# A change to a kernel

A Trainium2 kernel in raw Bass. Each change is traced through the code before it is run; then its result is given, and at the end why.

## The inputs

The reference program's inputs, by name, type and shape:

~~~text
L0_attn_x: float32 [2, 1024, 128]
L0_attn_Wq: float32 [1024, 128]
L0_attn_Wk: float32 [1024, 128]
L0_attn_Wv: float32 [1024, 128]
L0_attn_Wo: float32 [128, 1024]
L0_ffn_weight: float32 [128, 128]
L0_ffn_bias: float32 [128]
L0_ffn_delta_w: float32 [128, 4]
L0_ffn_delta_act: float32 [1]
L1_attn_W_qkv: float32 [128, 384]
L1_attn_b_qkv: float32 [384]
L1_attn_W_proj: float32 [128, 128]
L1_attn_b_proj: float32 [128]
L1_ffn_gate_w: float32 [16, 128]
L1_ffn_Wg: float32 [16, 512, 128]
L1_ffn_Wu: float32 [16, 512, 128]
L1_ffn_Wd: float32 [16, 128, 512]
L1_ffn_Sg: float32 [256, 128]
L1_ffn_Su: float32 [256, 128]
L1_ffn_Sd: float32 [128, 256]
~~~

## The kernel

This version passes the check below. Parts that the changes do not touch are left out, as marked.

~~~python
from contextlib import ExitStack
import numpy as np
import concourse.bass as bass
from concourse import mybir
P = 128
ALU = mybir.AluOpType
ACT = mybir.ActivationFunctionType
AX = mybir.AxisListType.X
F32 = mybir.dt.float32
F32R = mybir.dt.float32r
BF16 = mybir.dt.bfloat16
I32 = mybir.dt.int32
F16 = mybir.dt.float16
HOST_BF16 = mybir.dt.np(BF16)
BATCH, SEQ, D = 2, 1024, 128
TOK = BATCH * SEQ
NT = TOK // P
BT = SEQ // P
BANK = 512
# ... lines 20 to 31 left out
        self.eng, self.sem, self.n = eng, sem, 0
# ... lines 33 to 42 left out
    def wait_normed(self, eng, k, count=4):
        mine = [q for q in range(k + 1) if (q in self.by_vector) == (k in self.by_vector)]
        eng.wait_ge(self.normed_v if k in self.by_vector else self.normed, 4 * len(mine) - 4 + count)
# ... lines 46 to 50 left out
def norm_stats(dve, g, s, k, source=None):
    for t in quarter(k):
        of = g.X[:, t, :] if source is None else source[:, (t % 4) * D:(t % 4 + 1) * D]
# ... lines 54 to 57 left out
def norm_root(act, g, s, k):
    of = slice(4 * k, 4 * k + 4)
    act.wait_ge(s.moments, 4 * k + 4)
    act.activation(g.dev[:, of], g.moments[:, of, 1], ACT.Sqrt, bias=g.eps[:, 0:1]).then_inc(s.dev, 1)
def norm_inverse(dve, g, s, k):
    of = slice(4 * k, 4 * k + 4)
# ... lines 64 to 68 left out
def norm_apply(act, g, s, k, out):
    act.wait_ge(s.shift, k + 1)
    for t in quarter(k):
        act.activation(out[:, t, 0:D], g.X[:, t, :], ACT.Identity, bias=g.shift[:, t:t + 1],
                       scale=g.rdev[:, t:t + 1]).then_inc(s.normed, 1)
# ... lines 74 to 86 left out
def quantize_begin(dve, chain, src, dst, small, nblk, factor):
    amax, scale, rscale = small[:, 0, 0:nblk], small[:, 1, 0:nblk], small[:, 2, 0:nblk]
# ... lines 89 to 105 left out
class QuantFfn:
    def __init__(self, g, sem, name, after, norm_by_vector, next_banks):
        self.g, self.after, self.next_banks = g, after, next_banks
        self.norm, self.next = NormSems(sem, name + "n", norm_by_vector), NormSems(sem, name + "o", (3,))
        (self.chained, self.quanted, self.turned, self.yt, self.mapped, self.updated) = (
            sem(name + "_" + x) for x in "chained quanted turned yt mapped updated".split())
# ... lines 112 to 136 left out
    def turn(self, pe, k):
# ... lines 138 to 141 left out
        for j in range(4):
            at = (k % 2 * 4 + j) * P
            mm = pe.transpose(g.ps[4 + k % 2][:, j * P:(j + 1) * P], g.YN[k // 2][:, at:at + P], g.ident[:, :])
        mm.then_inc(self.turned, 1)
    def keep(self, act, k):
        g = self.g
        act.wait_ge(self.turned, k + 1)
        act.activation(g.XT[:, k * BANK:(k + 1) * BANK], g.ps[4 + k % 2], ACT.Copy).then_inc(self.yt, 1)
    def map(self, pe, k):
        g = self.g
        pe.wait_ge(self.yt, k + 1)
        for j in range(4):
            at = k * BANK + j * P
            mm = pe.matmul(g.ps[6 + k % 2][:, j * D:(j + 1) * D], g.XT[:, at:at + P], g.WQT[:, :], start=False, stop=True,
                           skip_group_check=True)
        mm.then_inc(self.mapped, 1)
    def update(self, act, k):
        act.wait_ge(self.mapped, k + 1)
        act.wait_ge(self.next.stats, 4 * k + 4)
# ... lines 161 to 164 left out
    def next_apply_vector(self, dve, k):
        dve.wait_ge(self.updated, k + 1)
        norm_apply_vector(dve, self.g, self.next, k, self.after)
    def next_turn(self, pe, k):
        if k >= 2:
            pe.wait_ge(self.next.xt, k - 1)
        norm_turn(pe, self.g, self.next, k, self.after, self.g.ps[self.next_banks + k % 2])
    def next_keep(self, act, k):
        norm_keep(act, self.g, self.next, k, self.g.ps[self.next_banks + k % 2])
E1 = 16
H0, DH0 = 16, 64
# ... lines 176 to 201 stand in the diff
def stage_front(nc, g, sem):
    f1, f2 = QuantFfn(g, sem, "ffn0", g.XN, (), 4), QuantFfn(g, sem, "ffn1", g.XNS, (1,), 0)
    y = Shared()
    (y.small, y.ident, y.x0, y.x1, y.consts, y.factors, y.bias, y.chained, y.wq, y.turned, y.wqt, y.logits, y.table) = (
# ... lines 206 to 216 stand in the diff
        OT = sb("OT", [P, PAIRS, TOK])
        WO = sb("WO", [P, PAIRS, D])
        W = sb("Wqkv", [P, 3, P])
        K, Q = sb("K", [P, 2, SEQ]), sb("Q", [P, 2, SEQ])
# ... lines 221 to 229 stand in the diff
        O = g.psum[:, 4 * BANK:6 * BANK]
        J = [g.ps[6], g.ps[7]]
        OUT = [g.psum[:, 2 * b * BANK:2 * (b + 1) * BANK] for b in range(2)]
        row = [slice(0, DH0), slice(DH0, P)]
        w_dram = g.i["c_Wqkv0"]
        last = 2 * PAIRS - 1
        g.qtmp, g.YN = (PR[6][:, :, :].rearrange("p h n -> p (h n)"),
                        [PR[7 + h][:, :, :].rearrange("p h n -> p (h n)") for h in range(2)])
# ... lines 238 to 240 left out
        def heads_out(p, b, at=0, end=SEQ):
            if isinstance(p, int):
                return OT[:, p, b * SEQ + at:b * SEQ + end]
            return OT[:, bass.ds(p, 1), b * SEQ + at:b * SEQ + end].rearrange("p o n -> p (o n)")
        def span(body):
            def run(eng):
                body(0, True)
                with eng.Fori(1, PAIRS - 1) as p:
                    body(p, True)
                body(PAIRS - 1, False)
            return run
        def slot(p, k):
            for n in (2 * k, 2 * k + 1):
                yield 2 * p + n // NU, n // NU, n % NU
        def unit_done(eng, s, u):
            if DIAGS[u]:
# ... lines 257 to 280 stand in the diff
                def next_weights(p):
# ... lines 282 to 308 stand in the diff
                sp.dma_start(W[:, :, :], w_dram[0].rearrange("d (k f) -> d k f", k=3)).then_inc(z.w, 16)
                sp.dma_start(WO[:, :, :], g.i["c_Wo"]).then_inc(z.wo, 16)
                for into, name in g.constants:
                    sp.dma_start(into, g.i[name]).then_inc(y.consts, 16)
# ... lines 313 to 331 stand in the diff
                        for s, b, u in slot(p, k):
                            if DIAGS[u]:
                                mask(s, u)
                        for s, b, u in slot(p, k):
                            add_up(pool, s, b, u, 1, z.summedB)
                pool.memset(g.ones[:, :], 1.0).then_inc(z.ones, 1)
                span(pair)(pool)
            @block.scalar
            def _(act):
# ... lines 341 to 347 stand in the diff
                                   scale=SCALE0 / CLAMP).then_inc(z.clamped, 1)
                def exponent(s, u):
# ... lines 350 to 356 stand in the diff
                    for k in range(SLOTS):
                        for s, b, u in slot(p, k):
# ... lines 359 to 369 stand in the diff
                        half = slice(k % 2 * BANK, (k % 2 + 1) * BANK)
                        into, done = ((Q[:, 0, half], z.query), (K[:, 0, half], z.key),
                                      (V[:, 0, 4 * (k % 2):4 * (k % 2) + 4, :].rearrange("p t f -> p (t f)"), z.value))[k // 2]
                        act.activation(into, J[k % 2], ACT.Copy).then_inc(done, 1)
                for into, name in ((W0, "L0_ffn_weight"), (wfactor, "L0_ffn_delta_w")):
                    act.dma_start(into[:, :], g.i[name]).then_inc(y.small, 16)
                act.dma_start(g.afactor[:, :], g.i["L0_ffn_delta_act"].partition_broadcast(P)).then_inc(y.small, 16)
# ... lines 377 to 380 left out
                act.activation(wfactor[:, :], wfactor[:, :], ACT.Tanh, scale=4.0).then_inc(y.factors, 1)
                act.activation(g.afactor[:, :], g.afactor[:, :], ACT.Tanh, scale=4.0).then_inc(y.factors, 1)
                act.wait_ge(y.factors, 2)
                act.activation(wfactor[:, :], wfactor[:, :], ACT.Exp, scale=0.5 * LN2).then_inc(y.factors, 1)
                act.activation(g.afactor[:, :], g.afactor[:, :], ACT.Exp, scale=0.5 * LN2).then_inc(y.factors, 1)
# ... lines 386 to 390 left out
                act.activation(g.bias4[:, :], g.bias4[:, :], ACT.Copy, scale=0.5).then_inc(y.bias, 1)
# ... lines 392 to 421 left out
                def residual(b):
                    act.wait_ge(z.summed, b + 1)
                    for j in range(2):
                        act.wait_ge(f2.norm.stats, 8 * b + 4 * j + 4)
                        act.activation(f2.flat(2 * b + j), OUT[b][:, j * BANK:(j + 1) * BANK], ACT.Copy).then_inc(z.added, 1)
# ... lines 427 to 429 left out
                act.wait_ge(z.added, 1)
# ... lines 431 to 436 left out
                act.wait_ge(z.added, 4)
# ... lines 438 to 460 left out
            def _(dve):
                def projected(s, b, k):
                    dve.wait_ge(z.projected, 6 * s + k + 1)
                    half = slice(k % 2 * BANK, (k % 2 + 1) * BANK)
                    if k < 2:
                        dve.tensor_copy(Q[:, b, half], J[k % 2]).then_inc(z.query, 1)
                    elif k < 4:
                        dve.tensor_copy(K[:, b, half], J[k % 2]).then_inc(z.key, 1)
# ... lines 469 to 506 stand in the diff
                    quantize_begin(dve, chain, W0[:, :], WQ[:, :], wsmall, NBLK, wfactor[:, :])
                    quantize_steps(dve, chain, WQ[:, :], wtmp[:, :])
                    quantize_round(dve, chain, WQ[:, :], wtmp[:, :])
                    quantize_scale(dve, WQ[:, :], wsmall, 0, NBLK).then_inc(y.wq, 1)
                dve.memset(g.eps[:, :], EPS).then_inc(y.wqt, 1)
                weights()
# ... lines 513 to 520 left out
                dve.wait_ge(y.turned, 1)
# ... lines 522 to 530 left out
                for k in range(2):
                    norm_inverse(dve, g, f1.next, k)
                f1.quant(dve, 1, "round")
                f1.quant(dve, 1, "scale")
                for k in (2, 3):
                    f1.next_stats(dve, k)
                for k in (2, 3):
# ... lines 538 to 546 stand in the diff
                    dve.wait_ge(z.summed, b + 1)
                    for k in (2 * b, 2 * b + 1):
                        norm_stats(dve, g, f2.norm, k, OUT[b][:, k % 2 * BANK:(k % 2 + 1) * BANK])
                summed_stats(0)
                for k in range(2):
                    norm_inverse(dve, g, f2.norm, k)
                dve.wait_ge(z.added, 2)
                norm_apply_vector(dve, g, f2.norm, 1, g.XN)
                dve.wait_ge(z.multiplied, 2 * NU * PAIRS)
                for phase in ("begin", "steps", "round", "scale"):
# ... lines 557 to 562 left out
                f2.quant(dve, 1, "begin")
                for k in range(2):
                    norm_inverse(dve, g, f2.next, k)
                f2.quant(dve, 1, "steps")
                f2.quant(dve, 1, "round")
                f2.quant(dve, 1, "scale")
                for k in (2, 3):
                    f2.next_stats(dve, k)
                for k in (2, 3):
                    norm_inverse(dve, g, f2.next, k)
# ... lines 573 to 652 stand in the diff
                            pe.matmul(OUT[b][:, j * BANK:(j + 1) * BANK], g.ident[:, :], f2.flat(2 * b + j), start=True,
                                      stop=False, skip_group_check=True)
# ... lines 655 to 661 stand in the diff
                def logits(k):
                    if k == 0:
                        pe.wait_ge(z.added, 4)
                        pe.wait_ge(y.consts, 16 * len(g.constants) + 32)
                    pe.wait_ge(f2.next.xt, k + 1)
                    for t in quarter(k):
                        mm = pe.matmul(g.ps[2][:, t * E1:(t + 1) * E1], g.XT[:, t * P:(t + 1) * P], g.gate[:, :],
# ... lines 669 to 672 left out
                pe.transpose(g.ps[7][:, 0:D], WQ[:, :], g.ident[:, :]).then_inc(y.turned, 1)
                pe.wait_ge(y.wqt, 2)
                pe.wait_ge(y.bias, 1)
                pe.wait_ge(z.ones, 1)
# ... lines 677 to 687 left out
                    f1.next_turn(pe, k)
                for k in (2, 3):
                    pe.wait_ge(f1.next.xt, k - 1)
                    f1.turn(pe, k)
                for k in (2, 3):
                    f1.map(pe, k)
# ... lines 694 to 714 stand in the diff
                for k in range(2):
                    f2.turn(pe, k)
                for k in range(2):
                    f2.map(pe, k)
                stir(pe, g, 0, g.XT[:, 0:BANK], 3)
                pe.wait_ge(z.added, 4)
                for k in (2, 3):
                    f2.begin_map(pe, k)
                stir(pe, g, 0, g.XT[:, 0:BANK], 4)
# ... lines 724 to 736 left out
INNER = 4 * D
SHARED = 2 * D
ROW = D + E1
NCH = P // E1
CW = TOK // NCH
HALF = INNER // 2
KB = INNER // P
SEARCH_STEPS, DIGIT = 15, 2
TRIES = 2 ** DIGIT - 1
MULTIPLES, SIGN = np.array([1, 3, 2]), np.int64(-2 ** 31)
# ... lines 747 to 750 left out
PART = E1 // QUARTERS
def stage_experts(nc, g, sem, n, final, prepared):
# ... lines 753 to 758 left out
     z.scaled, z.compared) = (
# ... lines 760 to 767 left out
    z.spread, z.indexed = sem(f"{n}_spread"), sem(f"{n}_indexed")
# ... lines 769 to 771 left out
    z.masked, z.copied, z.copied2, z.written = (sem(n + "_" + x) for x in "masked copied copied2 written".split())
    z.resummed, z.table, z.kept, z.acted, z.odd = (sem(n + "_" + x) for x in "resummed table kept acted odd".split())
    rows_dram = nc.dram_tensor(f"{n}_rows_dram", [TOK, ROW], F32).ap()
    sums = [nc.dram_tensor(f"{n}_{x}_dram", [TOK, D], F32).ap() for x in ("sum", "spare")]
# ... lines 776 to 779 left out
    with ExitStack() as tmp:
        def sb(name, shape, dt=F32):
            return tmp.enter_context(nc.sbuf_tensor(f"{n}_{name}", shape, dt))
        XNS, same, lower, units, moves, iota, tokid, SGU, SD = (
            g.XNS, g.same, g.lower, g.units, g.moves, g.iota, g.tokid, g.SGU, g.SD)
# ... lines 785 to 815 left out
        def totals(i):
            return ps[2 + i % 2][:, CW:CW + (TRIES + 1 if i == 0 else TRIES)]
        lists = [ps[f % 2][0:A16 * PART, 0:A16 * PART] for f in range(QUARTERS)]
        with nc.Block() as block:
# ... lines 820 to 881 left out
            def _(act):
# ... lines 883 to 896 left out
                def shared_half(k):
                    act.wait_ge(z.shareddown, k + 1)
                    act.activation(g.XB[:, 4 * k:4 * k + 4, :].rearrange("p t d -> p (t d)"), ps[k % 2], ACT.Copy,
                                   scale=0.5).then_inc(z.sharedhalf, 1)
# ... lines 901 to 945 left out
            def _(dve):
# ... lines 947 to 950 left out
                for k in range(TRIES):
                    value = int(MULTIPLES[k]) << (DIGIT * (SEARCH_STEPS - 1))
                    last = dve.memset(cand[:, k:k + 1], value if k < TRIES - 1 else value - 2 ** 31)
# ... lines 954 to 970 left out
                for i in range(SEARCH_STEPS):
                    dve.wait_ge(z.stepped, i + 1)
                    for k in range(TRIES - 1):
                        last = dve.tensor_scalar(junk[:, k, :], S2[:, :], cand[:, k:k + 1].bitcast(F32), 0.0, ALU.is_ge,
# ... lines 975 to 977 left out
                    if i == 0:
                        last = dve.tensor_scalar(junk[:, TRIES, :], S2[:, :], 2.0, 0.0, ALU.is_ge, ALU.add,
# ... lines 980 to 1011 left out
                def index(f):
                    dve.wait_ge(z.spread, f + 1)
                    dve.tensor_copy(IDX[:, PART * f:PART * (f + 1), :].rearrange("p e k -> p (e k)"),
                                    spreads[f]).then_inc(z.indexed, 1)
                row = "p q e c -> p q (e c)"
                def places(some):
                    turned = ps[2][:, 0:CW].rearrange("p (q e c) -> p q e c", q=2, c=NCH)
# ... lines 1019 to 1021 left out
                def as_float(first, end):
                    for F, I in ((FA, PA), (FB, PB)):
                        last = dve.tensor_copy(F[:, :, first:end, :, :],
# ... lines 1025 to 1028 left out
                for f in range(QUARTERS):
# ... lines 1030 to 1035 left out
                    of = "p c (a e) -> p c a e"
                    spread = bcast(iota[:, :].rearrange("p (a e) -> p a e", e=PART).unsqueeze(1), wide)
# ... lines 1038 to 1068 left out
                def mask(piece):
                    half, k = piece % 4, piece // 4
# ... lines 1071 to 1098 left out
            def _(pe):
# ... lines 1100 to 1136 left out
                def lifted(i):
                    pe.matmul(totals(i), g.half[:, :], g.offset[:, 0:TRIES + (i == 0)], start=True, stop=False,
                              skip_group_check=True)
# ... lines 1140 to 1182 left out
                def spread(f):
                    pe.wait_ge(z.listcopied, f + 1)
                    for h in range(A16 // 2):
                        mm = pe.matmul(spreads[f], g.spread[0:A16 * PART, h, :], LS[:, f, :, 2 * h:2 * h + 2],
                                       start=(h == 0), stop=(h == A16 // 2 - 1))
                    mm.then_inc(z.spread, 1)
# ... lines 1189 to 1267 left out
UNITS = 2 * BT
HALVES = 2 * STEPS1
KROWS = 9 * DH1
PARTS = 3
PROWS = PARTS * DH1
BROWS = PARTS * 2 * BT
MROW = KROWS + BROWS
KALL = MROW + 2
STACKS = 2
MPARTS = 2
MPRODUCTS = MPARTS * MPARTS * DH1
MROWS = MPRODUCTS + MPARTS * 2 * BT
# ... lines 1280 to 1283 left out
PRS = 4
# ... lines 1285 to 1307 left out
    banks, earlier, latest, singles = {}, {}, {}, 0
# ... lines 1309 to 1318 left out
    return banks, earlier, [latest[h][1] for h in range(4)]
def stage_alibi_attention(nc, g, sem):
    s_, last_norm = NormSems(sem, "at1n", (0, 2)), NormSems(sem, "at1o", (0, 1, 3))
    y, z = Shared(), Shared()
    (y.bscaled, y.projected, y.vdone, y.varea, y.high, y.rest, y.mid, y.split, y.table) = (
        sem("at1p_" + x) for x in "bscaled projected vdone varea high rest mid split table".split())
    (z.factors, z.vzero, z.vready, z.factored, z.maxed, z.reduced, z.halves,
     z.mready, z.mturned, z.mhigh, z.msplit, z.mrows, z.scored, z.exped, z.multiplied, z.taken,
     z.oturned, z.inverted, z.normed, z.yturned, z.yt, z.yt_last, z.out, z.biased, z.added, z.logits, z.table) = (
# ... lines 1328 to 1334 left out
    with ExitStack() as tmp:
        def sb(name, shape, dt=F32):
            return tmp.enter_context(nc.sbuf_tensor("at1_" + name, shape, dt))
        W, bq, bv, WP, HB = g.W1, g.bq, g.bv, g.WP, g.HB
        F = g.XB[:, :, :].rearrange("p (b t) d -> p b (t d)", b=2)
        SPL = sb("SPL", [P, 4, PARTS, SEQ], BF16)
        V = sb("V", [P, NT, D])
        Y = sb("Y", [P, NT, D])
        KS, QS = sb("KS", [P, STACKS, 4, SEQ], BF16), sb("QS", [P, STACKS, 4, SEQ], BF16)
        KM, QM = sb("KM", [P, STACKS, 2, SEQ], BF16), sb("QM", [P, STACKS, 2, SEQ], BF16)
        FAC = sb("FAC", [P, H1, P])
        VG = sb("VG", [P, 2, BT, 4, 32])
        PR = sb("PR", [P, PRS, 4, BANK])
# ... lines 1348 to 1352 left out
        PJ, V_BANKS = [2, 4, 2, 0], [6, 7, 4, 4]
        O = ps[4]
        banks, earlier, wide_last = ring_banks(ring_order())
# ... lines 1356 to 1379 left out
        def max_part_rows(eng, s, sides, done, skip=()):
# ... lines 1381 to 1537 left out
                def take(hs):
                    act.wait_ge(z.multiplied, BT * (hs + 1))
                    wait(act, z.oturned, hs - 1)
                    act.activation(OTS[:, hs % 2, :], O[:, :], ACT.Copy).then_inc(z.taken, 1)
# ... lines 1542 to 1690 left out
                def project(n):
                    side, b = n % 2, n // 2
                    pe.wait_ge(s_.xt, 2 * b + 2)
                    if n == 2:
                        pe.wait_ge(y.rest, 1)
                    for j in range(2):
                        mm = pe.matmul(ps[PJ[n] + j][:, :], W[:, side * D:(side + 1) * D],
                                       g.XT[:, b * SEQ + j * BANK:b * SEQ + (j + 1) * BANK], start=True, stop=True)
                    mm.then_inc(y.projected, 1)
# ... lines 1700 to 1751 left out
                def multiply(gu):
                    s, t, half, J = place(gu)
                    if gu == 0:
                        pe.wait_ge(y.varea, NT // 4)
                    if gu % UNITS == 0:
                        pe.wait_ge(z.vready, s + 1)
                    if J == 0:
                        wait(pe, z.taken, gu // BT)
                    if is_diagonal(gu):
                        pe.wait_ge(z.factored, diagonals(gu))
                    else:
                        pe.wait_ge(z.exped, 2 * gu + 2)
                    for h in range(4):
                        mm = pe.matmul(O[32 * h:32 * h + 32, :], VG[:, s % 2, J, h, :], PR[:, gu % PRS, h, :],
                                       start=(J == 0), stop=(J == BT - 1), skip_group_check=True)
                    mm.then_inc(z.multiplied, 1)
# ... lines 1768 to 1870 left out
def build(nc, i, out):
    with ExitStack() as ctx:
        def sb(name, shape, dt=F32):
            return ctx.enter_context(nc.sbuf_tensor(name, shape, dt))
        held = []
        def sem(name):
            held.append(nc.alloc_semaphore(name))
# ... lines 1878 to 1884 left out
        g.X, g.XN, g.XB = (sb(x, [P, NT, D]) for x in ("X", "XN", "XB"))
        g.XT = sb("XT", [P, TOK])
        g.XNS = sb("XNS", [P, NT, D + E1])
        g.gate = sb("gate", [P, E1])
        g.same, g.lower = sb("same", [P, P], BF16), sb("lower", [P, P], BF16)
        g.half, g.offset = sb("half", [P, P], BF16), sb("offset", [P, TRIES + 1], BF16)
# ... lines 1891 to 1893 left out
        g.own, g.spread = sb("own", [P, PART]), sb("spread", [P, A16 // 2, P], F16)
# ... lines 1895 to 1907 left out
        g.psum = ctx.enter_context(nc.psum_tensor("psum", [P, 8 * BANK], F32))
# ... lines 1909 to 1930 left out
    same = expert[:, None] == expert[None, :]
    a["c_same"] = same.astype(HOST_BF16)
    a["c_lower"] = (same & (chunk[:, None] < chunk[None, :])).astype(HOST_BF16)
    unit = 2 ** (DIGIT * np.arange(SEARCH_STEPS - 1, -1, -1))
# ... lines 1935 to 2003 left out
~~~

## The check

Each version is built for the chip and then run in the instruction-level simulator with its race detector on. The run must end, and the outputs must be finite and agree with the reference within bounds. A version can fail by a data race, a semaphore race, a deadlock, NaN or inf, wrong values, a read of memory that it has not written, or a refusal by the build. The simulator fills memory that was never written with NaN and refuses most reads of bytes that still belong to an earlier tile.

## Change 1, to the kernel above

~~~diff
--- before.py
+++ after.py
@@ -176,26 +176,35 @@
 PAIRS = H0 // 2
 SCALE0 = DH0 ** -0.5
 CLAMP = 50.0
-PIECES = [[(0, 0, 0, 512)], [(0, 0, 512, 512)],
-          [(1, 0, 512, 512)], [(1, 0, 128, 384), (7, 384, 896, 128)],
-          [(2, 0, 512, 512)], [(2, 0, 256, 256), (6, 256, 768, 256)],
-          [(3, 0, 512, 512)], [(3, 0, 384, 128), (5, 128, 640, 384)],
-          [(4, 0, 512, 512)]]
+ORDER = [2, 3, 4, 5, 0, 1, 6, 7]
+BLOCKS = [[(0, 2), (0, 3), (0, 0), (0, 1)], [(0, 4), (0, 5), (0, 6), (0, 7)], [(1, 2), (1, 3), (1, 6), (1, 7)],
+          [(2, 2), (2, 3), (2, 6), (2, 7)], [(3, 4), (3, 5), (3, 6), (3, 7)], [(3, 3), (5, 5), (1, 1), (7, 7)],
+          [(4, 4), (4, 5), (4, 6), (4, 7)], [(1, 4), (1, 5), (5, 6), (5, 7)], [(2, 4), (2, 5), (6, 6), (6, 7)]]
+def runs(blocks, at):
+    found = []
+    for n, (j, i) in enumerate(blocks):
+        q = ORDER.index(i) * P
+        if found and found[-1][0] == j and found[-1][2] + found[-1][3] == q:
+            found[-1][3] += P
+        else:
+            found.append([j, at + n * P, q, P])
+    return found
+PIECES = [(runs(u[0:2], 0), runs(u[2:4], 2 * P)) for u in BLOCKS]
 NU = len(PIECES)
-DIAGS = [[at for J, at, q, w in u if q == P * J] for u in PIECES]
-ADDS = [[(0, 128, (0, 0), None)],
+DIAGS = [[n * P for n, (j, i) in enumerate(u) if j == i] for u in BLOCKS]
+ADDS = [[(256, slice(2, 3), (0, slice(1, 2)), None)],
         [],
-        [(512, 512, (1, 0), (2, 0))],
-        [(128, 384, (0, 128), (3, 0)), (896, 128, None, (3, 384))],
-        [(512, 512, None, (4, 0))],
-        [(256, 256, None, (5, 0)), (768, 256, None, (5, 256))],
-        [(512, 512, None, (6, 0))],
-        [(384, 128, None, (7, 0)), (640, 384, None, (7, 128))],
-        [(512, 512, None, (8, 0))]]
+        [(256, slice(0, 1), (0, slice(0, 1)), (2, slice(0, 1))), (256, slice(3, 4), (1, slice(1, 2)), (2, slice(1, 2)))],
+        [(256, slice(0, 4, 3), None, (3, slice(0, 2)))],
+        [(256, slice(1, 2), (1, slice(0, 1)), (4, slice(0, 1))), (256, slice(3, 4), None, (4, slice(1, 2)))],
+        [(128, slice(1, 8, 2), None, (5, slice(0, 4)))],
+        [(256, slice(1, 4, 2), None, (6, slice(0, 2)))],
+        [(256, slice(1, 4, 2), None, (7, slice(0, 2)))],
+        [(256, slice(1, 4, 2), None, (8, slice(0, 2)))]]
 ADDED = [sum(len(a) for a in ADDS[:u]) for u in range(NU + 1)]
 MASKED = [sum(1 for d in DIAGS[:u] if d) for u in range(NU + 1)]
-ROWS = 32
 SLOTS = NU
+AHEAD = 4
 def wait(eng, sem, value):
     if not (isinstance(value, int) and value <= 0):
         eng.wait_ge(sem, value)
@@ -206,11 +215,10 @@
         sem("st_" + x) for x in "small ident x0 x1 consts factors bias chained wq turned wqt logits table".split())
     z = Shared()
     (z.w, z.ones, z.pooled, z.projected, z.query, z.key, z.value, z.scored, z.clamped, z.exped, z.masked,
-     z.multiplied, z.taken, z.summedA, z.summedB, z.totalled, z.copied, z.spread, z.inverted, z.kept,
-     z.broad, z.scaled, z.wo, z.summed, z.added) = (
+     z.multiplied, z.taken, z.summedA, z.summedB, z.totalled, z.inverted, z.scaled, z.wo, z.summed, z.added) = (
         sem("at0_" + x) for x in (
         "w ones pooled projected query key value scored clamped exped masked multiplied taken summedA summedB "
-        "totalled copied spread inverted kept broad scaled wo summed added").split())
+        "totalled inverted scaled wo summed added").split())
     with ExitStack() as tmp:
         def sb(name, shape, dt=F32):
             return tmp.enter_context(nc.sbuf_tensor(name, shape, dt))
@@ -221,9 +229,7 @@
         V = sb("V", [P, 2, BT, P])
         PR = [sb(f"PR{u}", [P, 2, BANK]) for u in range(NU)]
         ACC = [g.XN[:, :, :].rearrange("p (h t) d -> p h (t d)", h=2), sb("ACC1", [P, 2, SEQ])]
-        DS, RB = sb("DS", [P, BANK]), g.XB[:, 0:BT, :].rearrange("p t d -> p (t d)")
-        RC = sb("RC", [P, 2, BT])
-        r_dram = nc.dram_tensor("at0_r_dram", [2, SEQ], F32).ap()
+        RB = g.XB[:, 0:BT, :].rearrange("p t d -> p (t d)")
         g.ones = sb("ones", [P, P])
         g.bias4 = sb("bias4", [1, BANK])
         S = [g.psum[:, 2 * k * BANK:2 * (k + 1) * BANK].rearrange("p (h n) -> p h n", h=2) for k in range(2)]
@@ -257,24 +263,30 @@
                 eng.wait_ge(z.masked, MASKED[NU] * s + MASKED[u] + 1)
             else:
                 eng.wait_ge(z.exped, NU * s + u + 1)
+        def split(ap, n):
+            return ap.rearrange("p (x n) -> p x n", n=n)
+        def project_from(side, b, k, rows=slice(0, P)):
+            if side:
+                return g.XT[rows, b * SEQ + k * BANK:b * SEQ + (k + 1) * BANK]
+            return split(g.XT[rows, b * SEQ:(b + 1) * SEQ], 2 * P)[:, slice(0, 4, 3) if k else slice(1, 3), :]
         def add_up(eng, s, b, u, h, done):
             if u == 0:
                 wait(eng, z.totalled, s - 1)
             if ADDS[u]:
                 unit_done(eng, s, u)
-            for k, (to, w, first, second) in enumerate(ADDS[u]):
-                into = ACC[b][:, h, to:to + w]
+            for k, (n, to, first, second) in enumerate(ADDS[u]):
+                into = split(ACC[b][:, h, :], n)[:, to, :]
                 if second is None:
                     if h == 1:
                         eng.sem_inc(z.pooled, 1)
-                    eng.tensor_copy(into, PR[first[0]][:, h, first[1]:first[1] + w]).then_inc(done, 1)
+                    eng.tensor_copy(into, split(PR[first[0]][:, h, :], n)[:, first[1], :]).then_inc(done, 1)
                     continue
                 if first is None:
                     wait(eng, done, ADDED[NU] * s + ADDED[u] + k)
                     old = into
                 else:
-                    old = PR[first[0]][:, h, first[1]:first[1] + w]
-                eng.tensor_tensor(into, old, PR[second[0]][:, h, second[1]:second[1] + w], ALU.add).then_inc(done, 1)
+                    old = split(PR[first[0]][:, h, :], n)[:, first[1], :]
+                eng.tensor_tensor(into, old, split(PR[second[0]][:, h, :], n)[:, second[1], :], ALU.add).then_inc(done, 1)
         with nc.Block() as block:
             @block.sync
             def _(sp):
@@ -282,27 +294,10 @@
                     if isinstance(p, int):
                         return w_dram[p + 1].rearrange("d (k f) -> d k f", k=3)
                     return w_dram[bass.ds(p + 1, 1)].rearrange("o d (k f) -> (o d) k f", k=3)
-                def spread(s):
-                    sp.wait_ge(z.copied, s + 1)
-                    for r in range(4):
-                        sp.dma_start(RC[row[r % 2], r // 2, :], DS[ROWS * r:ROWS * r + 1, :].rearrange("o (p k) -> o p k", k=BT)
-                                     ).then_inc(z.spread, 16)
-                def broadcast(s):
-                    sp.wait_ge(z.inverted, s + 1)
-                    sp.dma_start(r_dram.rearrange("h (p k) -> p h k", k=BT), RC[:, :, :]).then_inc(z.kept, 16)
-                    sp.wait_ge(z.kept, 16 * s + 16)
-                    wait(sp, z.scaled, s)
-                    for h in range(2):
-                        sp.dma_start(RB[row[h], :], r_dram[h, :].partition_broadcast(DH0)).then_inc(z.broad, 16)
                 def pair(p, more):
                     if more:
                         sp.wait_ge(z.projected, 6 * (2 * p + 2))
                         sp.dma_start(W[:, :, :], next_weights(p)).then_inc(z.w, 16)
-                    if not (isinstance(p, int) and p == 0):
-                        spread(2 * p - 1)
-                        broadcast(2 * p - 1)
-                    spread(2 * p)
-                    broadcast(2 * p)
                 for b, loaded in enumerate((y.x0, y.x1)):
                     sp.dma_start(g.X[:, b * BT:(b + 1) * BT, :], g.i["L0_attn_x"][b].rearrange("(t p) d -> p t d", p=P)
                                  ).then_inc(loaded, 16)
@@ -313,19 +308,16 @@
                 for into, name in ((g.bv, "c_bv"), (g.HB, "c_bproj")):
                     sp.dma_start(into[:, :], g.i[name].partition_broadcast(P)).then_inc(y.consts, 16)
                 span(pair)(sp)
-                spread(2 * PAIRS - 1)
-                broadcast(2 * PAIRS - 1)
             @block.gpsimd
             def _(pool):
                 def mask(s, u):
                     pool.wait_ge(z.exped, NU * s + u + 1)
                     pool.sem_inc(z.pooled, 1)
                     v = PR[u][:, :, :].rearrange("p h (i n) -> p (h i) n", n=P)
-                    even = DIAGS[u] == [0, 2 * P]
-                    for at in DIAGS[u][0:1] if even else DIAGS[u]:
-                        blocks = v[:, at // P::2 if even else 4, :]
-                        last = pool.affine_select(out=blocks, in_=blocks, compare_op=ALU.is_ge, fill=0.0, base=0,
-                                                  pattern=[[0, 4 if even else 2], [1, P]], channel_multiplier=-1)
+                    whole = len(DIAGS[u]) == 4
+                    blocks = v if whole else v[:, DIAGS[u][0] // P::4, :]
+                    last = pool.affine_select(out=blocks, in_=blocks, compare_op=ALU.is_ge, fill=0.0, base=0,
+                                              pattern=[[0, 8 if whole else 2], [1, P]], channel_multiplier=-1)
                     last.then_inc(z.masked, 1)
                 def pair(p, more):
                     for k in range(SLOTS):
@@ -341,7 +333,7 @@
                 def clamp(s, b, u):
                     act.wait_ge(z.scored, NU * s + u + 1)
                     wait(act, z.multiplied, NU * (s - 1) + u + 1)
-                    through = ADDED[max(u, 3) + 1] - ADDED[NU]
+                    through = ADDED[max(u, 4) + 1] - ADDED[NU]
                     wait(act, z.summedA, ADDED[NU] * s + through)
                     wait(act, z.summedB, ADDED[NU] * s + through)
                     act.activation(PR[u][:, :, :], S[(b + u) % 2][:, :, :], ACT.Tanh,
@@ -350,7 +342,7 @@
                     act.wait_ge(z.clamped, NU * s + u + 1)
                     act.activation(PR[u][:, :, :], PR[u][:, :, :], ACT.Exp, scale=CLAMP).then_inc(z.exped, 1)
                 def take(s, b, p, half):
-                    act.wait_ge(z.multiplied, NU * s + NU - 1 + half)
+                    act.wait_ge(z.multiplied, NU * s + NU)
                     act.activation(heads_out(p, b, half * BANK, (half + 1) * BANK), O[:, half * BANK:(half + 1) * BANK],
                                    ACT.Copy).then_inc(z.taken, 1)
                 def pair(p, more):
@@ -359,11 +351,6 @@
                             clamp(s, b, u)
                         for s, b, u in slot(p, k):
                             exponent(s, u)
-                        if k == 0 and not (isinstance(p, int) and p == 0):
-                            for half in range(2):
-                                take(2 * p - 1, 1, p - 1, half)
-                        if k in (4, 5):
-                            take(2 * p, 0, p, k - 4)
                 def first_copies(first, end):
                     for k in range(first, end):
                         act.wait_ge(z.projected, k + 1)
@@ -469,38 +456,40 @@
                     else:
                         dve.tensor_copy(V[:, b, 4 * (k % 2):4 * (k % 2) + 4, :].rearrange("p t f -> p (t f)"), J[k % 2]
                                         ).then_inc(z.value, 1)
-                def copy_totals(s):
+                def take(s, b, p):
+                    dve.wait_ge(z.multiplied, NU * s + NU)
+                    for half in range(2):
+                        dve.tensor_copy(heads_out(p, b, half * BANK, (half + 1) * BANK), O[:, half * BANK:(half + 1) * BANK]
+                                        ).then_inc(z.taken, 1)
+                def invert(s):
                     dve.wait_ge(z.totalled, s + 1)
-                    wait(dve, z.spread, 64 * s)
-                    dve.tensor_copy(DS[:, :], J[0]).then_inc(z.copied, 1)
-                def invert(s):
-                    dve.wait_ge(z.spread, 64 * s + 64)
-                    dve.reciprocal(RC[:, :, :], RC[:, :, :]).then_inc(z.inverted, 1)
+                    wait(dve, z.scaled, s)
+                    for j in range(2):
+                        dve.reciprocal(RB[:, j * BANK:(j + 1) * BANK], J[j]).then_inc(z.inverted, 1)
                 def scale(s, b, p):
-                    dve.wait_ge(z.broad, 32 * s + 32)
+                    dve.wait_ge(z.inverted, 2 * s + 2)
                     dve.wait_ge(z.taken, 2 * s + 2)
                     dve.tensor_tensor(heads_out(p, b), heads_out(p, b), RB[:, :], ALU.mult).then_inc(z.scaled, 1)
                 def pair(p, more):
                     first = isinstance(p, int) and p == 0
-                    for k in range(SLOTS):
-                        for s, b, u in slot(p, k):
-                            add_up(dve, s, b, u, 0, z.summedA)
-                        if k < 3 or 4 <= k < 7 and more:
-                            projected(2 * p + 1 + k // 4, 1 - k // 4, 2 * (k % 4))
-                            projected(2 * p + 1 + k // 4, 1 - k // 4, 2 * (k % 4) + 1)
-                        if not first:
-                            if k == 0:
-                                invert(2 * p - 2)
-                            if k == 2:
-                                scale(2 * p - 2, 0, p - 1)
-                            if k == 3:
-                                copy_totals(2 * p - 1)
-                            if k == 5:
-                                invert(2 * p - 1)
-                            if k == 6:
-                                scale(2 * p - 1, 1, p - 1)
-                        if k == 7:
-                            copy_totals(2 * p)
+                    for n in range(2 * NU):
+                        add_up(dve, 2 * p + n // NU, n // NU, n % NU, 0, z.summedA)
+                        if n == 1 and not first:
+                            take(2 * p - 1, 1, p - 1)
+                        if n == 10:
+                            take(2 * p, 0, p)
+                        if n in (1, 3, 5):
+                            projected(2 * p + 1, 1, n - 1)
+                            projected(2 * p + 1, 1, n)
+                        if n in (10, 12, 14) and more:
+                            projected(2 * p + 2, 0, n - 10)
+                            projected(2 * p + 2, 0, n - 9)
+                        if n == 7 and not first:
+                            invert(2 * p - 1)
+                            scale(2 * p - 1, 1, p - 1)
+                        if n == 16:
+                            invert(2 * p)
+                            scale(2 * p, 0, p)
                 def weights():
                     chain = Chain(dve, y.chained)
                     dve.wait_ge(y.factors, 4)
@@ -538,9 +527,6 @@
                     norm_inverse(dve, g, f1.next, k)
                 f1.next_apply_vector(dve, 3)
                 span(pair)(dve)
-                invert(last - 1)
-                copy_totals(last)
-                scale(last - 1, 0, PAIRS - 1)
                 invert(last)
                 scale(last, 1, PAIRS - 1)
                 def summed_stats(b):
@@ -573,80 +559,124 @@
                 f2.next_apply_vector(dve, 3)
             @block.tensor
             def _(pe):
-                def project(s, b, k):
-                    if k == 0:
-                        wait(pe, z.copied, s - 2)
-                        wait(pe, z.value, 2 * s - 1)
-                    elif k == 1:
-                        wait(pe, z.value, 2 * s)
-                    elif k < 4:
-                        pe.wait_ge(z.query, 2 * s + k - 1)
-                    else:
-                        pe.wait_ge(z.key, 2 * s + k - 3)
-                    at = b * SEQ + k % 2 * BANK
+                def project_first(k):
+                    if k in (2, 3):
+                        pe.wait_ge(z.query, k - 1)
+                    elif k > 3:
+                        pe.wait_ge(z.key, k - 3)
                     if k < 4:
                         for c in range(2):
-                            mm = pe.matmul(J[k % 2][row[c], :], W[:, k // 2, row[c]], g.XT[:, at:at + BANK],
+                            mm = pe.matmul(J[k % 2][row[c], :], W[:, k // 2, row[c]], project_from(k // 2, 0, k % 2),
                                            start=True, stop=True, skip_group_check=True)
                     else:
                         for t in range(4):
                             for c in range(2):
-                                first = at + t * P + DH0 * c
+                                first = k % 2 * BANK + t * P + DH0 * c
                                 mm = pe.matmul(J[k % 2][row[c], t * P:(t + 1) * P], g.XT[:, first:first + DH0],
                                                W[:, 2, :], start=True, stop=True, skip_group_check=True)
                     mm.then_inc(z.projected, 1)
+                def project(s, b, side, first):
+                    if first and side == 0:
+                        wait(pe, z.inverted, 2 * s - 4)
+                        pe.wait_ge(z.value, 2 * s)
+                    elif first:
+                        pe.wait_ge((z.query, z.key)[side - 1], 2 * s + 2)
+                    for t in range(4 if side == 2 else 1):
+                        for x in range(2):
+                            rows = row[x if first else 1 - x]
+                            for c in range(2):
+                                if side < 2:
+                                    mm = pe.matmul(J[x][row[c], :], W[rows, side, row[c]], project_from(side, b, x, rows),
+                                                   start=first, stop=not first, skip_group_check=True)
+                                else:
+                                    at = b * SEQ + x * BANK + t * P + DH0 * c
+                                    mm = pe.matmul(J[x][row[c], t * P:(t + 1) * P], g.XT[rows, at:at + DH0], W[rows, 2, :],
+                                                   start=first and t == 0, stop=not first, skip_group_check=True)
+                            if not first and (side < 2 or t == 3):
+                                mm.then_inc(z.projected, 1)
                 def scores(s, b, u):
                     if u == 0:
                         pe.wait_ge(z.query, 2 * s + 2)
                         pe.wait_ge(z.key, 2 * s + 2)
                     wait(pe, z.clamped, NU * s + u - 1)
-                    for j, at, q, w in PIECES[u]:
+                    (near, far) = PIECES[u]
+                    joined = len(near) == len(far) == 1 and near[0][0] == far[0][0]
+                    for j, at, q, w in (near if joined else near + far):
                         for h in range(2):
-                            mm = pe.matmul(S[(b + u) % 2][:, h, at:at + w], K[row[h], b, j * P:(j + 1) * P],
-                                           Q[row[h], b, q:q + w], start=True, stop=True)
+                            for c in range(2):
+                                into, of = S[(b + u) % 2][row[c], h, at:at + w], Q[row[h], b, q:q + w]
+                                if joined:
+                                    into = S[(b + u) % 2][row[c], h, :]
+                                    of = split(Q[row[h], b, :], 2 * P)[:, q // (2 * P)::(far[0][2] - q) // (2 * P), :]
+                                mm = pe.matmul(into, K[row[h], b, j * P + DH0 * c:j * P + DH0 * (c + 1)], of,
+                                               start=True, stop=True, skip_group_check=True)
                     mm.then_inc(z.scored, 1)
-                def multiply(s, b, u):
-                    if u == 0:
+                def multiply(s, b, u, swap, first):
+                    if first and u == 0:
                         pe.wait_ge(z.value, 2 * s + 2)
-                    if u < 2:
-                        wait(pe, z.taken, 2 * s - 1 + u)
-                    unit_done(pe, s, u)
-                    for j, at, q, w in PIECES[u]:
+                        wait(pe, z.taken, 2 * s)
+                    if first:
+                        unit_done(pe, s, u)
+                    for n in range(2):
+                        for side in range(2):
+                            rows = row[side if first != swap else 1 - side]
+                            for j, at, q, w in PIECES[u][side][n:n + 1]:
+                                for h in range(2):
+                                    mm = pe.matmul(O[row[h], q:q + w], V[rows, b, j, row[h]], PR[u][rows, h, at:at + w],
+                                                   start=(first and u == 0), stop=(not first and u == NU - 1),
+                                                   skip_group_check=True)
+                    if not first:
+                        mm.then_inc(z.multiplied, 1)
+                def totals(s, b, value, first):
+                    if first:
+                        pe.wait_ge(z.summedA, ADDED[NU] * (s + 1))
+                        pe.wait_ge(z.summedB, ADDED[NU] * (s + 1))
+                        wait(pe, z.inverted, 2 * s)
+                        pe.wait_ge(z.value, value)
+                    for j in range(2):
+                        rows = row[j if first else 1 - j]
                         for h in range(2):
-                            mm = pe.matmul(O[row[h], q:q + w], V[:, b, j, row[h]], PR[u][:, h, at:at + w],
-                                           start=(u < 2), stop=(u >= NU - 2), skip_group_check=True)
-                    mm.then_inc(z.multiplied, 1)
-                def totals(s, b, value):
-                    pe.wait_ge(z.summedA, ADDED[NU] * (s + 1))
-                    pe.wait_ge(z.summedB, ADDED[NU] * (s + 1))
-                    pe.wait_ge(z.value, value)
-                    for h in range(2):
-                        for j in range(2):
-                            at = (2 * h + j) * ROWS
-                            mm = pe.matmul(J[0][at:at + ROWS, :], g.ones[:, 0:ROWS], ACC[b][:, h, j * BANK:(j + 1) * BANK],
-                                           start=True, stop=True, skip_group_check=True)
-                    mm.then_inc(z.totalled, 1)
+                            mm = pe.matmul(J[j][row[h], :], g.ones[rows, 0:DH0], ACC[b][rows, h, j * BANK:(j + 1) * BANK],
+                                           start=first, stop=not first, skip_group_check=True)
+                    if not first:
+                        mm.then_inc(z.totalled, 1)
                 def pair(p, more):
-                    first = isinstance(p, int) and p == 0
-                    for k in range(SLOTS):
-                        if k + 1 < SLOTS or more:
-                            for s, b, u in slot(p + (k + 1) // SLOTS, (k + 1) % SLOTS):
-                                scores(s, b, u)
-                        if k == 4 and more:
-                            pe.wait_ge(z.w, 16 * p + 32)
-                        if k < 3 or 4 <= k < 7 and more:
-                            project(2 * p + 1 + k // 4, 1 - k // 4, 2 * (k % 4))
-                            project(2 * p + 1 + k // 4, 1 - k // 4, 2 * (k % 4) + 1)
-                        if k == 3 and not first:
-                            totals(2 * p - 1, 1, 4 * p + 4)
-                        if k == 7:
-                            totals(2 * p, 0, 4 * p + (6 if more else 4))
-                        if k == 8 and not more:
-                            pe.wait_ge(z.wo, 16)
-                            pe.wait_ge(z.clamped, 2 * NU * PAIRS)
-                            out(0, 0, 2)
-                        for s, b, u in slot(p, k):
-                            multiply(s, b, u)
+                    begin = isinstance(p, int) and p == 0
+                    def unit(n):
+                        return 2 * p + n // NU, n // NU % 2, n % NU
+                    for n in range(2 * NU if more else 2 * NU - AHEAD):
+                        turned = n == 0 or n == NU and more
+                        if turned:
+                            if n:
+                                pe.wait_ge(z.w, 16 * p + 32)
+                            project(2 * p + 1 + n // NU, 1 - n // NU, 0, True)
+                            scores(*unit(n + AHEAD))
+                        multiply(*unit(n), n % 2 == 1, True)
+                        if turned:
+                            project(2 * p + 1 + n // NU, 1 - n // NU, 0, False)
+                        else:
+                            scores(*unit(n + AHEAD))
+                        multiply(*unit(n), n % 2 == 1, False)
+                        k = n % NU
+                        if 1 <= k <= 4 and (n < NU or more):
+                            project(2 * p + 1 + n // NU, 1 - n // NU, (k + 1) // 2, k % 2 == 1)
+                        if n in (5, 6) and not begin:
+                            totals(2 * p - 1, 1, 4 * p + 4, n == 5)
+                        if n in (14, 15):
+                            totals(2 * p, 0, 4 * p + 6, n == 14)
+                    if not more:
+                        pe.wait_ge(z.wo, 16)
+                        for n in (14, 15, 16):
+                            multiply(*unit(n), False, True)
+                        totals(2 * p, 0, 4 * p + 4, True)
+                        pe.wait_ge(z.clamped, 2 * NU * PAIRS)
+                        out(0, 0, 1)
+                        for n in (14, 15, 16):
+                            multiply(*unit(n), False, False)
+                        multiply(*unit(17), True, True)
+                        totals(2 * p, 0, 4 * p + 4, False)
+                        out(0, 1, 2)
+                        multiply(*unit(17), True, False)
                 def out(b, first, end):
                     if first == 0:
                         for j in range(2):
@@ -655,7 +685,7 @@
                     for p in range(first, end):
                         pe.wait_ge(z.scaled, 2 * p + b + 1)
                         for t in range(BT):
-                            mm = pe.matmul(OUT[b][:, t * P:(t + 1) * P], OT[:, p, b * SEQ + t * P:b * SEQ + (t + 1) * P],
+                            mm = pe.matmul(OUT[b][:, t * P:(t + 1) * P], heads_out(p, b, ORDER.index(t) * P, (ORDER.index(t) + 1) * P),
                                            WO[:, p, :], start=False, stop=(p == PAIRS - 1), skip_group_check=True)
                         if p == PAIRS - 1:
                             mm.then_inc(z.summed, 1)
@@ -694,21 +724,23 @@
                 pe.wait_ge(z.w, 16)
                 pe.wait_ge(f1.updated, 4)
                 for k in range(4):
-                    project(0, 0, k)
+                    project_first(k)
                 for k in (2, 3):
                     f1.next_turn(pe, k)
                 for k in (4, 5):
-                    project(0, 0, k)
-                scores(0, 0, 0)
-                scores(0, 0, 1)
-                pe.wait_ge(f1.next.xt, 4)
+                    project_first(k)
+                for u in range(AHEAD):
+                    scores(0, 0, u)
+                    if u == 1:
+                        pe.wait_ge(f1.next.xt, 4)
                 span(pair)(pe)
-                pe.wait_ge(z.copied, last)
-                totals(last, 1, 2 * last + 2)
-                out(0, 2, PAIRS)
+                out(0, 2, PAIRS - 1)
+                totals(last, 1, 2 * last + 2, True)
+                out(0, PAIRS - 1, PAIRS)
+                totals(last, 1, 2 * last + 2, False)
                 out(1, 0, PAIRS)
                 pe.wait_ge(z.taken, 2 * last + 2)
-                pe.wait_ge(z.copied, last + 1)
+                pe.wait_ge(z.inverted, 2 * last + 2)
                 pe.wait_ge(z.added, 2)
                 for k in range(2):
                     f2.begin_map(pe, k)
~~~

### Trace

1. Inventory, in diff order.
 - Tables: `ORDER`, `BLOCKS`, `runs`, `PIECES`, `DIAGS`, `ADDS`, `AHEAD`. Queries are stored permuted.
 - Semaphores copied, spread, kept, broad go. `DS`, `RC`, `r_dram` go.
 - `split` and `project_from` are new, `add_up` is reshaped. SP loses its spread and broadcast DMAs.
 - `mask` is one select per unit. `clamp` uses `max(u, 4)`.
 - ACT's `take` leaves its pair loop. DVE gains `take`, and `invert` reads J.
 - PE: half-row `project`, `scores`, `multiply`, `totals`, a new pair loop, `out`, start and tail.

2. Tables. `ORDER` places blocks 2,3,4,5 at 0,128,256,384 and 0,1,6,7 at 512,640,768,896. Unit 0 gives near [0,0,0,256] and far [0,256,512,256]; unit 5 gives q=128,384 and 640,896. The pairs j≤i appear 36 times over nine units, none twice. Near is always below 512 and far at or above it, so side 0 stays in O's first bank and side 1 in the second.

3. Do the sums match? ACC in 256-chunks is c0=(2,3), c1=(4,5), c2=(0,1), c3=(6,7). ADDS[0] copies unit 0's second half to c2. ADDS[2] makes c0 and c3 from units 0, 1 and 2. ADDS[3] uses `slice(0, 4, 3)`, c0 and c3. ADDS[4] makes c1 from units 1 and 4. ADDS[5] in 128-chunks hits 1,3,5,7, which are blocks 3,5,1,7, unit 5's order. The rest hit c1 and c3. Every chunk is written before it is added to.
 ADDED = 0,1,1,3,4,6,7,8,9,10. `through` for u≤4 is 6-10=-4, past ADDS[4], the last reader of PR[1]. The in-place waits 10s+ADDED[u]+k cover earlier adds.

4. Mask. Unit 0 selects blocks 2 and 6 of 8, one per head. Unit 5 takes all 8 with pattern `[[0, 8],[1, P]]`. ADDS[2] reads PR[0]'s first half while the mask may write its second: the bytes are disjoint.

5. Layout. `project_from(0, b, 0)` takes natural chunks 1,2 (blocks 2..5); k=1 takes 0 and 3. This equals `ORDER`. K and V stay natural. Joined `scores` slices: unit 0 `0::2`, unit 1 `1::2`, unit 2 `0::3`, each two chunks. `out` reads `ORDER.index(t) * P`. Is a 3-D moving operand into a 2-D output accepted? The passing `spread` already pairs `LS[:, f, :, 2 * h:2 * h + 2]` with `spreads[f]`, which DVE copies as a 2-D tile.

6. Accumulation bits. The Trainium skill's PSUM page says a starting matmul clears the whole bank over the quadrants written, and later ones overwrite where clear. `multiply` starts only for u=0 first pass: one piece per bank and head. Later columns overwrite, second passes add. V's `start=first and t == 0` clears each J bank and 64-row half once; t=1..3 overwrite, the second pass adds. `totals` starts once per bank and half.

7. Do two row tiles meet in one bank? That page names this a collision. `scores` ties contraction rows h to bank h. `project` first pass uses row x for J[x], the second 1-x, with other matmuls between. `multiply`, n even: side 0 lower then upper; n odd: upper then lower, so neighbouring units join on one tile, and scores stand between the passes. In the tail, 13 ends lower, 14..16 first are lower, second upper, 17 first upper, second lower after `totals` and `out`. No two adjacent ones clash.

8. J's owners. `project` at n=0 waits inverted ≥ 2(2p+1)-4 = 4p-2, the count after invert(2p-2); at n=9, 4p, after invert(2p-1). `totals` waits value 4p+4 and 4p+6, the copies last made from J, and inverted 2s. Increments per s remain six: side<2 gives two, side 2 gives one per x at t=3. DVE's triples n=1,3,5 and 10,12,14 take k=0..5.

9. O's owners. `multiply` u=0 waits taken 2s. DVE takes after multiplied 9s+9, two increments: s=0..14 give 30. The last take must be ACT's: its `def take` stays, now waiting for 9s+9, but its call lies in lines left out. ACT's increments need multiplied 144, after PE's wait for taken 30, so no earlier wait can be met by them.

10. Deadlock, pair start. PE n=0: project first (value 4p+2), scores(4) waits clamped for units to 2, multiply(0) needs DVE's n=1 take, which needs only add_up(0), unit 0 scored earlier. DVE takes before `projected`, so the second project pass follows. n=3 waits key, copied at DVE n=3, from PE n=2. n=5 scores unit 9 needs that key too.

11. Middle. n=9: scores(13) needs clamp of unit 11, which needs multiplied of unit 2 and scored at n=7. DVE n=10 take needs PE n=8 only. n=14 scores unit 18 needs key from DVE n=12, projected at PE n=11. totals(2p) n=14 needs value from DVE n=14, projected at n=13; add_up(14) needs exp 14, thus score 15, issued at n=11. DVE n=16 waits totalled from n=15. No cycle.

12. Last pair. Loop n=0..13 scores to unit 17. First passes 14..16 need exp 16, after clamp 17, which needs multiplied 8. DVE n=16 waits for second `totals`, which follows multiply(17) first; that needs Pool's mask only. `out(0, 1, 2)` needs scaled 3. After the span: scaled 13, then inverted 30, scaled 15, totalled 16, scaled 16.
 Start: scores(0,0,2) and 3 wait clamped 1 and 2, from units 0 and 1, already issued.

13. RB. `invert` waits scaled s before overwriting; `scale` waits inverted 2s+2 and taken 2s+2. J holds each head's total on its own 64 rows, so no broadcast is needed; reciprocal has one PSUM input, legal on DVE. Any earlier users of XB would be in lines left out.

14. W, Q, K, V reuse. SP's reload waits projected 6(2p+2), and PE waits w before n=9. DVE writes Q, K, V only after projections that follow the older reads in PE order; that skill's TensorE page says matmuls complete in program order. S's reuse as `OUT[0]` waits clamped 162.

15. Weighing. Riskiest is J shared by projections and totals, closed by `wait(pe, z.inverted, 2 * s - 4)` and `pe.wait_ge(z.value, value)`. The tables, counts and bank orders agree, and no cycle was found. Residual doubt lies in unseen uses of removed names. The forecast is a pass.

Verdict before the run: it passes the check (chance of passing: 83 in 100).

### Result

The version failed with a data race.

~~~text
PsumBankConflict: PSUM bank conflict (core 0): PE WRITE(psum) and the earlier PE WRITE(psum) both use PSUM bank 6, partitions 0-31, and nothing orders them: the earlier instruction is PE instruction #98 and engine PE is only synchronized with PE instructions through #93. PSUM collision: two Tensor Engine matmuls from different row tiles (stationary operands at SBUF partitions 0 and 64, tiling mode 64x64) write the same PSUM bank quadrant (partitions 0-63 and 0-63) without ordering. The PE array runs different row tiles of one tiling mode concurrently; on trn2 this is NRT error 1004 (PSUM_COLLISION) at 4 or more fp32 columns per matmul and silently wrong sums at 1-2 columns.
Prior Instruction I-2075 :  PE Matmult wait:S[at0_value]>=2 out=[dt.float32@psum_set+3072:[[4096, 64], [1, 512]]] in=[dt.float32@XT_set+1280:[[2048, 64], [1, 512]], dt.float32@Wqkv_set:[[384, 64], [1, 64]]] start_tensor_calc=True stop_tensor_calc=False tile_size=(64, 64) tile_position=(0, 0) 
Current Instruction I-2090 :  PE Matmult out=[dt.float32@psum_set+3072:[[4096, 64], [1, 512]]] in=[dt.float32@XT_set+132352:[[2048, 64], [1, 512]], dt.float32@Wqkv_set+24576:[[384, 64], [1, 64]]] start_tensor_calc=False stop_tensor_calc=True tile_size=(64, 64) tile_position=(64, 0) 
~~~

## Trying a fix

Step 7 asked whether two row tiles meet in one bank and relied on matmuls between passes. Prior I-2075, PE #98, is `project`'s first pass into bank 6 from partition 0; I-2090 is its second, from 64. Waits reach only #93, likely unit 2's scores. Each second pass, `multiply` and `totals` included, needs a completion wait.

~~~diff
--- before.py
+++ after.py
@@ -216,8 +216,9 @@
     z = Shared()
     (z.w, z.ones, z.pooled, z.projected, z.query, z.key, z.value, z.scored, z.clamped, z.exped, z.masked,
-     z.multiplied, z.taken, z.summedA, z.summedB, z.totalled, z.inverted, z.scaled, z.wo, z.summed, z.added) = (
+     z.multiplied, z.taken, z.summedA, z.summedB, z.totalled, z.inverted, z.scaled, z.wo, z.summed, z.added,
+     z.halfprojected, z.halfmultiplied, z.halftotalled) = (
         sem("at0_" + x) for x in (
         "w ones pooled projected query key value scored clamped exped masked multiplied taken summedA summedB "
-        "totalled inverted scaled wo summed added").split())
+        "totalled inverted scaled wo summed added halfprojected halfmultiplied halftotalled").split())
     with ExitStack() as tmp:
         def sb(name, shape, dt=F32):
@@ -582,4 +583,6 @@
                     elif first:
                         pe.wait_ge((z.query, z.key)[side - 1], 2 * s + 2)
+                    else:
+                        pe.wait_ge(z.halfprojected, 3 * s + side - 2)
                     for t in range(4 if side == 2 else 1):
                         for x in range(2):
@@ -595,4 +598,6 @@
                             if not first and (side < 2 or t == 3):
                                 mm.then_inc(z.projected, 1)
+                    if first:
+                        mm.then_inc(z.halfprojected, 1)
                 def scores(s, b, u):
                     if u == 0:
@@ -618,4 +623,6 @@
                     if first:
                         unit_done(pe, s, u)
+                    else:
+                        pe.wait_ge(z.halfmultiplied, NU * s + u + 1)
                     for n in range(2):
                         for side in range(2):
@@ -626,6 +633,5 @@
                                                    start=(first and u == 0), stop=(not first and u == NU - 1),
                                                    skip_group_check=True)
-                    if not first:
-                        mm.then_inc(z.multiplied, 1)
+                    mm.then_inc(z.halfmultiplied if first else z.multiplied, 1)
                 def totals(s, b, value, first):
                     if first:
@@ -634,4 +640,6 @@
                         wait(pe, z.inverted, 2 * s)
                         pe.wait_ge(z.value, value)
+                    else:
+                        pe.wait_ge(z.halftotalled, s + 1)
                     for j in range(2):
                         rows = row[j if first else 1 - j]
@@ -639,6 +647,5 @@
                             mm = pe.matmul(J[j][row[h], :], g.ones[rows, 0:DH0], ACC[b][rows, h, j * BANK:(j + 1) * BANK],
                                            start=first, stop=not first, skip_group_check=True)
-                    if not first:
-                        mm.then_inc(z.totalled, 1)
+                    mm.then_inc(z.halftotalled if first else z.totalled, 1)
                 def pair(p, more):
                     begin = isinstance(p, int) and p == 0
@@ -672,4 +679,5 @@
                         pe.wait_ge(z.clamped, 2 * NU * PAIRS)
                         out(0, 0, 1)
+                        pe.wait_ge(z.halfmultiplied, 2 * NU * PAIRS - 1)
                         for n in (14, 15, 16):
                             multiply(*unit(n), False, False)
~~~

Each second pass now waits for its first pass to complete. Counts are three projections for each s from 1, nine units and one total per s; the tail waits 143 before units 14 to 16 swap tiles. Every awaited increment stands earlier in PE order, so no cycle arises. Three semaphores replace four removed ones. The risks are a further fault hidden behind this stop, and left-out lines. A pass is more likely than not. Chance of passing: 72 in 100.

The patched version passed the check.

The run confirms that completion waits between the passes satisfy the checker; no chip ran the patched version. The patch cures the missing order in `project`, `multiply` and `totals`, and keeps the split. It gives up overlap of a second pass with its own first. In the tail, the wait for 143 makes the waits of units 14 to 16 redundant. No other printed place needs mending. The hunks for `multiply`, `totals` and the tail were not run alone.

## Why change 1 failed

The Trainium skill's PSUM page gives the deciding rule: different row tiles may not access one PSUM bank at the same time, and software must synchronize them.

Before the change `project`, `multiply` and `totals` contracted over all 128 partitions in one matmul, so no bank received partial sums from two row tiles. `scores` did use two row tiles, but each head wrote its own bank.

Whether this pair would do harm on a chip is unclear. The message gives error 1004 for a real overlap, while the skill's TensorE page measures matmul starts and ends in program order, and other matmuls separate this pair.

The trace in hindsight. Step 7 asked the right question and cited the collision rule, then closed it with "with other matmuls between" and "No two adjacent ones clash". The rule asks for synchronization, not distance.

The printed code showed the gap: with `first` false `project` had no wait at all, and its first pass incremented nothing, since `mm.then_inc(z.projected, 1)` stood under `if not first`. `multiply` and `totals` had the same shape. Step 7 never examined the two passes of `totals`, which use row j and then row 1 - j on `J[j]`.

Its tile sequence recounts correctly: 13 ends lower, 17 begins upper. Its clause that `scores` stand between the passes of `multiply` is false where `turned` holds: there only the second pass of `project` stands between them. In the tail, the first passes of units 15 and 16 also follow that of unit 14, so the patched version waits for all three before the second pass of 14.

Step 8's wait values 4p-2 and 4p hold, but they guard `J` between owners, not between the two passes of one owner. Step 6 checked that the second pass adds on the right bits, which says nothing about overlap. Step 15's claim that the "bank orders agree" repeats step 7's error.

Two slips played no part in the failure. Step 14 gives the wait before `OUT[0]` as clamped 162, but `2 * NU * PAIRS` is 144. Step 4 says that the mask may still write `PR[0]` while `ADDS[2]` reads it, but `add_up` for unit 0 has already waited for that mask.

To carry over. When a change makes different row tiles of one tiling mode write one PSUM bank and quadrant, as this split contraction does, look for a completion wait, direct or through a chain of waits, or an explicit drain between the two tiles' writes; matmuls placed between them do not satisfy the checker.
